# A change to a kernel

A Trainium2 kernel in Tile for eight cores. Each change is traced through the code before it is run; then its result is given, and at the end why.

## The reference

~~~python
import numpy as np
import jax
import jax.numpy as jnp
def _softmax(x, axis=-1):
    return jax.nn.softmax(x, axis=axis)
def _gelu(x):
    return jax.nn.gelu(x, approximate=True)
def _silu(x):
    return jax.nn.silu(x)
def _sigmoid(x):
    return jax.nn.sigmoid(x)
def _layernorm(x, axis=-1, eps=1e-05):
    m = jnp.mean(x, axis=axis, keepdims=True)
    v = jnp.var(x, axis=axis, keepdims=True)
    return (x - m) / jnp.sqrt(v + eps)
def _scatter_add(tgt, idx, src, axis=0):
    return tgt.at[idx].add(src)
def _segment_sum(src, seg, n):
    return jax.ops.segment_sum(src, seg, n)
kernel_name = 'mk_adj_resnorm_d1_adj_r2_649efa'
def setup_float32(seed: int=0):
    np.random.seed(seed)
    _w = jnp.asarray
    def _rec_inputs():
        import jax
        import jax.numpy as jnp
        _gk = jax.random.key(0)
        x = -0.000929 + 1 * jax.random.normal(jax.random.fold_in(_gk, 1), (8192, 128), jnp.float32)
        _w = (1.0 + jnp.arange(8192, dtype=jnp.float32)) ** (-0.5)
        _w = _w / _w.mean()
        _pij = jnp.clip(0.00195312 * _w[:, None] * _w[None, :], 0.0, 1.0)
        _a = jax.random.uniform(jax.random.fold_in(_gk, 2), (8192, 8192)) < _pij
        _af = _a.astype(jnp.float32)
        adj = _af
        return (x, adj)
    x, adj = _rec_inputs()
    def _L0_gnn_setup():
        import jax, jax.numpy as jnp
        import numpy as np
        N, IN_DIM, OUT_DIM, HEADS = (2048, 128, 128, 4)
        D_K = OUT_DIM // HEADS
        NEG_SLOPE = 0.2
        key = jax.random.key(0)
        k1, k2, k3, k4, k5 = jax.random.split(key, 5)
        H = jax.random.normal(k1, (N, IN_DIM), dtype=jnp.float32)
        A = jax.random.randint(k2, (N, N), 0, 2).astype(jnp.float32)
        W = jax.random.normal(k3, (OUT_DIM, IN_DIM), dtype=jnp.float32) * (1.0 / np.sqrt(IN_DIM))
        a_l = jax.random.normal(k4, (HEADS, D_K), dtype=jnp.float32) * 0.1
        a_r = jax.random.normal(k5, (HEADS, D_K), dtype=jnp.float32) * 0.1
        return {'H': H, 'A': A, 'W': W, 'a_l': a_l, 'a_r': a_r}
    _L0_gnn_all = _L0_gnn_setup()
    _L0_gnn_in = {k: v for k, v in _L0_gnn_all.items() if k in ('W', 'a_l', 'a_r')}
    del _L0_gnn_all
    return {'x': x, 'adj': adj, 'L0_gnn_W': _L0_gnn_in['W'], 'L0_gnn_a_l': _L0_gnn_in['a_l'], 'L0_gnn_a_r': _L0_gnn_in['a_r']}
def reference_float32(x, adj, L0_gnn_W, L0_gnn_a_l, L0_gnn_a_r):
    import jax
    import jax.numpy as jnp
    def _L0_gnn_ref(H, A, W, a_l, a_r):
        import jax, jax.numpy as jnp
        import numpy as np
        N, IN_DIM, OUT_DIM, HEADS = (2048, 128, 128, 4)
        D_K = OUT_DIM // HEADS
        NEG_SLOPE = 0.2
        n = H.shape[0]
        A_tilde = A + jnp.eye(n, dtype=A.dtype)
        mask = A_tilde > 0
        Wh = (H @ W.T).reshape(n, HEADS, D_K)
        score_l = jnp.einsum('nhd,hd->nh', Wh, a_l)
        score_r = jnp.einsum('nhd,hd->nh', Wh, a_r)
        e = score_l[:, :, None] + score_r.T[None, :, :]
        e = jnp.where(e >= 0, e, NEG_SLOPE * e)
        e = jnp.where(mask[:, None, :], e, -jnp.inf)
        alpha = jax.nn.softmax(e, axis=2)
        out = jnp.einsum('nhm,mhd->nhd', alpha, Wh).reshape(n, OUT_DIM)
        return jax.nn.elu(out)
    x = _layernorm(x + _L0_gnn_ref(x, adj, L0_gnn_W, L0_gnn_a_l, L0_gnn_a_r), axis=-1)
    return x
_drawn_inputs = setup_float32
def setup_float32(seed=0):
    import zlib
    import numpy as np
    out = dict(_drawn_inputs(seed))
    spreads = {}
    factors = {}
    for name, (base, spread) in spreads.items():
        noise = np.random.default_rng([zlib.crc32(name.encode()), seed]).standard_normal(out[name].shape)
        drawn = base * np.exp(spread * noise) if base else spread * noise
        out[name] = jnp.asarray(drawn.astype(out[name].dtype))
    for name, factor in factors.items():
        out[name] = (out[name] * factor).astype(out[name].dtype)
    return out
def setup_inputs():
    return {k: jnp.asarray(v).astype(jnp.bfloat16) for k, v in setup_float32(0).items()}
def reference(**inputs):
    out = reference_float32(**{k: v.astype(jnp.float32) for k, v in inputs.items()})
    return jax.tree.map(lambda v: v.astype(jnp.bfloat16), out)
~~~

## The kernel

This version passes the check below.

~~~python
from contextlib import ExitStack
import concourse.bass as bass
import concourse.tile as tile
from concourse import mybir
BF = mybir.dt.bfloat16
F32 = mybir.dt.float32
ALU = mybir.AluOpType
AF = mybir.ActivationFunctionType
PSUM = bass.MemoryType.PSUM
N = 8192
ROWS = 1024
NB = 8
H = 4
D = 32
DA = D + 1
BIG = 128.0
C_ROWS = 124
POOL_SHARE = 1.75
CHUNK = 13
KINDS = "DCDCDCDCDCDCD" * 5
NT = len(KINDS)
SHORT = 38
GROUPS = [(13 * q + a, 13 * q + b) for q in range(5) for a, b in ((0, 4), (4, 7), (7, 10), (10, 13))]
BUFS = {"raw": 10, "m": 6, "mc": 5, "pd": 4, "pp": 8, "pc": 10, "xt": 2, "w": 1}
def make_tiles():
    tiles = []
    j = 0
    for t, k in enumerate(KINDS):
        rows = C_ROWS if k == "C" else 128
        if t == SHORT:
            rows = N - sum(C_ROWS if q == "C" else 128 for q in KINDS) + 128
        tiles.append((j, rows))
        j += rows
    assert j == N and 0 < tiles[SHORT][1] <= 128 and KINDS[SHORT] == "D"
    return tiles
class Plan:
    LAT = 0.16
    def __init__(self, bufs, start):
        self.steps = []
        self.free = {k: [(0.0, i) for i in range(n)] for k, n in bufs.items()}
        self.start = start
    def add(self, eng, dur, due, deps, emit, acq=(), rel=(), ready=0.0, out_lat=None):
        s = dict(eng=eng, dur=dur, due=due, deps=[d for d in deps if d is not None], emit=emit,
                 acq=list(acq), rel=list(rel), ready=ready, end=None, lat=self.LAT if out_lat is None else out_lat)
        self.steps.append(s)
        return s
    def run(self):
        uses, held, freed = {}, {}, {}
        for s in self.steps:
            for key in s["rel"]:
                uses[key] = uses.get(key, 0) + 1
        engines = {}
        for i, s in enumerate(self.steps):
            s["n"] = i
            engines.setdefault(s["eng"], []).append(s)
        now = {e: self.start.get(e, 0.0) for e in engines}
        order = []
        left = len(self.steps)
        while left:
            e = min((e for e in engines if engines[e]), key=lambda q: now[q])
            t = now[e]
            best, soon = None, None
            for s in engines[e]:
                r = s["ready"]
                for d in s["deps"]:
                    if d["end"] is None:
                        r = None
                        break
                    r = max(r, d["end"] + (d["lat"] if d["eng"] != e else 0.0))
                if r is None:
                    continue
                for key in s["acq"]:
                    fl = self.free[key[0]]
                    if not fl:
                        r = None
                        break
                    r = max(r, min(fl)[0])
                if r is None:
                    continue
                if r <= t + 1e-9:
                    if best is None or (s["due"], s["n"]) < (best["due"], best["n"]):
                        best = s
                elif soon is None or r < soon:
                    soon = r
            if best is None:
                later = [now[q] for q in engines if q != e and engines[q] and now[q] > t]
                same = [q for q in engines if q != e and engines[q] and now[q] == t]
                nxt = min(later) if later else None
                if soon is not None:
                    nxt = soon if nxt is None else min(nxt, soon)
                if same and (nxt is None or True):
                    nxt = (t + 0.005) if nxt is None else min(nxt, t + 0.005)
                assert nxt is not None, "plan is stuck"
                assert t < 400, "plan is stuck"
                now[e] = max(nxt, t + 0.001)
                continue
            s = best
            for key in s["acq"]:
                fl = self.free[key[0]]
                b = min(fl)
                fl.remove(b)
                held[key] = b[1]
            s["begin"] = t
            s["end"] = now[e] = t + s["dur"]
            for key in s["rel"]:
                uses[key] -= 1
                freed[key] = max(freed.get(key, 0.0), s["end"])
                if uses[key] == 0:
                    self.free[key[0]].append((freed[key] + s["lat"], held[key]))
            engines[e].remove(s)
            order.append(s)
            left -= 1
        order.sort(key=lambda s: (s["begin"], s["n"]))
        self.held = held
        return order
def input_shard_spec():
    return {"adj": (("core_a", "core_b", "hbm"), None)}
def kernel(tc: tile.TileContext, ins: dict, outs: list) -> None:
    nc = tc.nc
    x, adj, W, a_l, a_r = (
        ins["x"], ins["adj"], ins["L0_gnn_W"], ins["L0_gnn_a_l"], ins["L0_gnn_a_r"],
    )
    out = outs[0]
    tiles = make_tiles()
    c_tiles = [t for t in range(NT) if KINDS[t] == "C"]
    c_index = {t: i for i, t in enumerate(c_tiles)}
    ET = mybir.EngineType
    with ExitStack() as es:
        cst = es.enter_context(tc.tile_pool(name="cst", bufs=1))
        psp = es.enter_context(tc.tile_pool(name="psp", bufs=1, space=PSUM))
        es.enter_context(
            tc.manual_schedule(engines={ET.PE, ET.Activation, ET.DVE, ET.Pool, ET.SP})
        )
        pid = nc.sync.partition_id()
        def ctile(shape, dt, name):
            return cst.tile(shape, dt, name=name)
        buf = {
            "raw": [ctile([128, ROWS], BF, f"raw{i}") for i in range(BUFS["raw"])],
            "m": [ctile([128, ROWS], BF, f"m{i}") for i in range(BUFS["m"])],
            "mc": [ctile([128, ROWS], BF, f"mc{i}") for i in range(BUFS["mc"])],
            "pd": [ctile([128, 3, ROWS], BF, f"pd{i}") for i in range(BUFS["pd"])],
            "pp": [ctile([128, ROWS], BF, f"pp{i}") for i in range(BUFS["pp"])],
            "pc": [ctile([128, ROWS], BF, f"pc{i}") for i in range(BUFS["pc"])],
            "xt": [psp.tile([128, ROWS], F32, name=f"xt{i}") for i in range(BUFS["xt"])],
            "w": [psp.tile([128, 512], F32, name=f"w{i}") for i in range(BUFS["w"])],
        }
        acc = [psp.tile([128, 512], F32, name=f"acc{b}") for b in range(3)]
        WT = ctile([128, 128], BF, "WT")
        xoT = ctile([128, ROWS], BF, "xoT")
        xT = ctile([128, N], BF, "xT")
        Wn = ctile([128, 128], BF, "Wn")
        acol = ctile([128, 2], BF, "acol")
        xown = ctile([128, NB, 128], BF, "xown")
        dgb = ctile([128, NB, 128], BF, "dgb")
        def load_x(q):
            nc.sync.dma_start_transpose(
                xT[:, q * 2048 : (q + 1) * 2048].rearrange("p (a f) -> p a f", a=1),
                x[q * 2048 : (q + 1) * 2048, :],
            )
        nc.scalar.dma_start(out=Wn[:], in_=W[:, :])
        nc.scalar.dma_start(out=acol[:, 0:1], in_=a_l[:, :].rearrange("h (d o) -> (h d) o", o=1))
        nc.gpsimd.dma_start(out=acol[:, 1:2], in_=a_r[:, :].rearrange("h (d o) -> (h d) o", o=1))
        nc.scalar.preload_act_table_set("natural_log_exp_and_others")
        load_x(0)
        nc.sync.dma_start_transpose(
            xoT[:].rearrange("p (a f) -> p a f", a=1), x[bass.ds(pid * ROWS, ROWS), :]
        )
        nc.sync.dma_start_transpose(WT[:].rearrange("p (a f) -> p a f", a=1), W[:, :])
        hm = ctile([128, H], F32, "hm")
        nc.vector.memset(hm[:], 0.0)
        for h in range(H):
            nc.vector.memset(hm[h * D : (h + 1) * D, h : h + 1], 1.0)
        epsc = ctile([128, 1], F32, "epsc")
        nc.vector.memset(epsc[:], 1e-5)
        ident = ctile([128, 128], BF, "ident")
        sel = ctile([128, H, 128], BF, "sel")
        nc.gpsimd.memset(sel[:], 0.0)
        nc.gpsimd.affine_select(
            out=sel[:], in_=sel[:], compare_op=ALU.not_equal, fill=1.0,
            base=-C_ROWS, pattern=[[-1, H], [0, 128]], channel_multiplier=1,
        )
        nc.gpsimd.affine_select(
            out=sel[:, :, 0:C_ROWS], in_=sel[:, :, 0:C_ROWS], compare_op=ALU.not_equal, fill=BIG,
            base=0, pattern=[[0, H], [-1, C_ROWS]], channel_multiplier=1,
        )
        nc.gpsimd.memset(ident[:], 0.0)
        nc.gpsimd.affine_select(
            out=ident[:], in_=ident[:], compare_op=ALU.not_equal, fill=1.0,
            base=0, pattern=[[-1, 128]], channel_multiplier=1,
        )
        Aext = ctile([128, 8], BF, "Aext")
        nc.vector.tensor_scalar(out=Aext[:, 0:4], in0=hm[:], scalar1=acol[:, 0:1], scalar2=None, op0=ALU.mult)
        nc.vector.tensor_scalar(out=Aext[:, 4:8], in0=hm[:], scalar1=acol[:, 1:2], scalar2=None, op0=ALU.mult)
        wv = buf["w"][0]
        nc.tensor.matmul(wv[:, 0:8], lhsT=Wn[:], rhs=Aext[:], start=True, stop=True)
        wlr = ctile([128, 8], BF, "wlr")
        nc.vector.tensor_copy(out=wlr[:], in_=wv[:, 0:8])
        wlrep = ctile([128, H, 128], BF, "wlrep")
        nc.vector.tensor_copy(
            out=wlrep[:], in_=wlr[:, 0:4].rearrange("p (h o) -> p h o", o=1).broadcast_to([128, H, 128])
        )
        Grow = ctile([H, ROWS], BF, "Grow")
        Gb = [ctile([128, ROWS], BF, f"Gb{h}") for h in range(H)]
        gp = buf["xt"][0]
        for u in range(2):
            us = slice(u * 512, (u + 1) * 512)
            nc.tensor.matmul(gp[0:H, us], lhsT=wlr[:, 0:4], rhs=xoT[:, us], start=True, stop=True)
        nc.scalar.activation(Grow[:], gp[0:H, :], AF.Exp, scale=0.8)
        def acc_mm(ib, c0, c1, lhsT, rhs):
            b, s = divmod(ib, 3)
            st = not started[b]
            started[b] = True
            nc.tensor.matmul(
                acc[b][:, s * H * DA + c0 : s * H * DA + c1], lhsT=lhsT, rhs=rhs,
                start=st, stop=True, skip_group_check=True,
            )
        started = [False] * 3
        plan = Plan(BUFS, {"SP": 3.8, "PE": 7.0, "ACT": 7.6, "DVE": 4.0, "POOL": 8.0})
        def place(key):
            return buf[key[0]][plan.held[key]]
        def add(*a, **k):
            return plan.add(*a, **k)
        X0, XO, WTT = 5.0, 6.0, 6.8
        c_step, d_step, t0 = 4.05, 3.65, 11.0
        due = {}
        nd = 0
        for t in range(NT):
            if KINDS[t] == "C":
                due[t] = t0 + c_step * c_index[t]
            else:
                due[t] = t0 + d_step * nd
                nd += 1
        raw = {}
        xq = {0: None}
        gfill = []
        for i in range(BUFS["mc"]):
            gfill.append(
                add("SP", 0.25, t0 - 9 + 0.1 * i, [], lambda i=i: nc.sync.dma_start(out=buf["mc"][i][C_ROWS:128, :], in_=Grow[:]),
                    ready=7.5, out_lat=2.0)
            )
        n_x = 1
        def load(t):
            j0 = tiles[t][0]
            nc.sync.dma_start_transpose(
                place(("raw", t))[:].rearrange("p (a f) -> p a f", a=1), adj[:, j0 : j0 + 128]
            )
        for t in range(NT):
            if n_x < 4 and tiles[t][0] + 2000 >= n_x * 2048 and t >= 3 * n_x:
                xq[n_x] = add("SP", 1.8, due[t] - 14.01, [], lambda q=n_x: load_x(q), out_lat=2.0)
                n_x += 1
            raw[t] = add("SP", 0.9, due[t] - 14.0, [], lambda t=t: load(t), acq=[("raw", t)], out_lat=2.0)
        def xdep(t):
            return xq[min(3, (tiles[t][0] + 127) // 2048)]
        g_done = []
        for h in range(H):
            def g_mm(h=h):
                g = place(("xt", f"g{h}"))
                for u in range(2):
                    us = slice(u * 512, (u + 1) * 512)
                    nc.tensor.matmul(g[:, us], lhsT=wlrep[:, h, :], rhs=xoT[:, us], start=True, stop=True)
            def g_act(h=h):
                nc.scalar.activation(Gb[h][:], place(("xt", f"g{h}"))[:], AF.Exp, scale=0.8)
            s = add("PE", 0.86, h * 0.01, [], g_mm, acq=[("xt", f"g{h}")], ready=XO)
            g_done.append(add("ACT", 0.92, h * 0.01, [s], g_act, rel=[("xt", f"g{h}")]))
        TH, NTH, F1, F2 = {}, {}, {}, {}
        V1 = [ctile([128, hi - lo, H, DA], BF, f"V1_{g}") for g, (lo, hi) in enumerate(GROUPS)]
        V2 = [
            ctile([128, len([t for t in range(lo, hi) if KINDS[t] == "C"]), H, DA], BF, f"V2_{g}")
            for g, (lo, hi) in enumerate(GROUPS)
        ]
        group_of = {t: g for g, (lo, hi) in enumerate(GROUPS) for t in range(lo, hi)}
        th_ok, f1_ok, f2_ok, nth_ok = {}, {}, {}, {}
        for c in range(NT // CHUNK):
            lo, hi = c * CHUNK, (c + 1) * CHUNK
            n = CHUNK * H
            for dct, nm in ((TH, "TH"), (NTH, "NTH"), (F1, "F1"), (F2, "F2")):
                dct[c] = ctile([128, n], F32, f"{nm}{c}")
            w = ("w", f"s{c}")
            dl = due[lo] - 8.0 if c else 0.005
            def sc_mm(lo=lo, hi=hi, w=w):
                rp = place(w)
                for t in range(lo, hi):
                    j0 = tiles[t][0]
                    nc.tensor.matmul(
                        rp[:, (t - lo) * H : (t - lo + 1) * H], lhsT=xT[:, j0 : j0 + 128], rhs=wlr[:, 4:8],
                        start=True, stop=True, skip_group_check=True,
                    )
            def sc_act(dst, scale, c=c, n=n, w=w):
                nc.scalar.activation(dst[c][:], place(w)[:, 0:n], AF.Exp, scale=scale)
            s = add("PE", 0.5, dl, [xdep(hi - 1)], sc_mm, acq=[w], ready=X0)
            th_ok[c] = add("ACT", 0.25, dl, [s], lambda f=sc_act: f(TH, -0.8), rel=[w])
            f1_ok[c] = add("ACT", 0.25, dl, [s], lambda f=sc_act: f(F1, 1.0), rel=[w])
            f2_ok[c] = add("ACT", 0.25, dl, [s], lambda f=sc_act: f(F2, 0.2), rel=[w])
            nth_ok[c] = add(
                "DVE", 0.08, dl, [th_ok[c]],
                lambda c=c: nc.vector.tensor_scalar(
                    out=NTH[c][:], in0=TH[c][:], scalar1=-1.0, scalar2=-BIG, op0=ALU.mult, op1=ALU.add
                ),
            )
        def per_tile(dct, t):
            c = t // CHUNK
            return dct[c], (t - c * CHUNK) * H
        v_ok = {}
        for g, (lo, hi) in enumerate(GROUPS):
            n = hi - lo
            c = lo // CHUNK
            w = ("w", f"v{g}")
            cs = [t for t in range(lo, hi) if KINDS[t] == "C"]
            a, b = cs[0] - lo, cs[-1] - lo + 1
            dl = due[lo] - 4.0 if g else 0.02
            def v_mm(lo=lo, hi=hi, w=w):
                vp = place(w)
                for t in range(lo, hi):
                    j0 = tiles[t][0]
                    nc.tensor.matmul(
                        vp[:, (t - lo) * 128 : (t - lo + 1) * 128], lhsT=xT[:, j0 : j0 + 128], rhs=WT[:],
                        start=True, stop=True, skip_group_check=True,
                    )
            def fcol(dct, lo=lo, n=n):
                f, o = per_tile(dct, lo)
                return f[:, o : o + n * H].rearrange("p (t h o) -> p t h o", h=H, o=1)
            def vsrc(w=w, n=n):
                return place(w)[:, 0 : n * 128].rearrange("p (t h d) -> p t h d", h=H, d=D)
            def v_den(g=g, a=a, b=b, fcol=fcol):
                nc.gpsimd.tensor_copy(out=V1[g][:, :, :, D : D + 1], in_=fcol(F1))
                nc.gpsimd.tensor_copy(out=V2[g][:, :, :, D : D + 1], in_=fcol(F2)[:, a:b:2])
            def v1_mul(g=g, n=n, fcol=fcol, vsrc=vsrc):
                nc.vector.tensor_tensor(
                    out=V1[g][:, :, :, 0:D], in0=vsrc(), in1=fcol(F1).broadcast_to([128, n, H, D]), op=ALU.mult
                )
            def v2_mul(g=g, a=a, b=b, k=len(cs), fcol=fcol, vsrc=vsrc):
                nc.vector.tensor_tensor(
                    out=V2[g][:, :, :, 0:D], in0=vsrc()[:, a:b:2],
                    in1=fcol(F2)[:, a:b:2].broadcast_to([128, k, H, D]), op=ALU.mult,
                )
            s = add("PE", 0.06 * n, dl, [xdep(hi - 1)], v_mm, acq=[w], ready=WTT)
            s0 = add("POOL", 0.35, dl, [f1_ok[c], f2_ok[c]], v_den)
            s1 = add("DVE", 0.07 + 0.135 * n, dl, [s, f1_ok[c]], v1_mul, rel=[w])
            s2 = add("DVE", 0.07 + 0.135 * len(cs), dl, [s, f2_ok[c]], v2_mul, rel=[w])
            v_ok[g] = [s0, s1, s2]
        def product(t, src, h):
            rows = tiles[t][1]
            g = group_of[t]
            p, o = src()
            for ib in range(NB):
                sl = slice(ib * 128, (ib + 1) * 128)
                pv = p[0:rows, sl] if o is None else p[0:rows, o, sl]
                acc_mm(ib, h * DA, (h + 1) * DA, pv, V1[g][0:rows, t - GROUPS[g][0], h, :])
        def c_tile(t):
            rows = tiles[t][1]
            g = group_of[t]
            c = t // CHUNK
            mk = ("mc", t)
            def mask():
                nc.vector.tensor_scalar(
                    out=place(mk)[0:rows, :], in0=place(("raw", t))[0:rows, :], scalar1=0.0, scalar2=None,
                    op0=ALU.is_gt,
                )
            def mterm():
                vv = V2[g][0:rows, c_index[t] - c_index[[q for q in range(*GROUPS[g]) if KINDS[q] == "C"][0]]]
                for ib in range(NB):
                    acc_mm(
                        ib, 0, H * DA, place(mk)[0:rows, ib * 128 : (ib + 1) * 128], vv.rearrange("p h d -> p (h d)")
                    )
            m = add("DVE", 0.345, due[t] - 6.0, [raw[t]] + gfill, mask, acq=[mk], rel=[("raw", t)])
            for h in range(H):
                xk, pk = ("xt", f"x{t}.{h}"), ("pc", f"{t}.{h}")
                def xmm(h=h, xk=xk):
                    for u in range(2):
                        us = slice(u * 512, (u + 1) * 512)
                        nc.tensor.matmul(
                            place(xk)[:, us], lhsT=sel[:, h, :], rhs=place(mk)[:, us], start=True, stop=True
                        )
                def xact(h=h, xk=xk, pk=pk):
                    nth, o = per_tile(NTH, t)
                    nc.scalar.activation(
                        place(pk)[0:rows, :], place(xk)[0:rows, :], AF.Relu, bias=nth[0:rows, o + h : o + h + 1]
                    )
                s = add("PE", 0.44, due[t] + h - 6.0, [m], xmm, acq=[xk], rel=[mk])
                s = add("ACT", 1.0, due[t] + h, [s, nth_ok[c]], xact, acq=[pk], rel=[xk])
                add("PE", 0.23, due[t] + h + 2.0, [s] + v_ok[g], lambda h=h, pk=pk: product(t, lambda: (place(pk), None), h),
                    rel=[pk])
            add("PE", 0.46, due[t] + 3.0, [m] + v_ok[g], mterm, rel=[mk])
        n_pool = 0
        def d_tile(t, n):
            nonlocal n_pool
            rows = tiles[t][1]
            g = group_of[t]
            c = t // CHUNK
            mk = ("m", t)
            npool = min(2, max(1, int(round((n + 1) * POOL_SHARE)) - n_pool))
            n_pool += npool
            nv = H - npool
            def mask():
                nc.vector.tensor_scalar(
                    out=place(mk)[0:rows, :], in0=place(("raw", t))[0:rows, :], scalar1=0.0, scalar2=None,
                    op0=ALU.is_gt,
                )
            def grow(dst, h):
                th, o = per_tile(TH, t)
                nc.vector.tensor_scalar(
                    out=dst, in0=Gb[h][0:rows, :], scalar1=th[0:rows, o + h : o + h + 1], scalar2=None, op0=ALU.max
                )
            m = add("DVE", 0.345, due[t] - 1.5, [raw[t]], mask, acq=[mk], rel=[("raw", t)])
            for h in range(npool):
                pk = ("pp", f"{t}.{h}")
                s = add("DVE", 0.4, due[t] - 1.0 + 0.01 * h, [g_done[h], th_ok[c]],
                        lambda h=h, pk=pk: grow(place(pk)[0:rows, :], h), acq=[pk])
                s = add("POOL", 2.09, due[t] + h, [s, m],
                        lambda pk=pk: nc.gpsimd.tensor_tensor(
                            out=place(pk)[0:rows, :], in0=place(pk)[0:rows, :], in1=place(mk)[0:rows, :], op=ALU.mult
                        ), rel=[mk])
                add("PE", 0.23, due[t] + 4.0 + 2 * h, [s] + v_ok[g],
                    lambda h=h, pk=pk: product(t, lambda: (place(pk), None), h), rel=[pk])
            dk = ("pd", t)
            last = []
            for k in range(nv):
                h = npool + k
                last.append(
                    add("DVE", 0.4, due[t] - 0.5 + 0.01 * k, [g_done[h], th_ok[c]],
                        lambda h=h, k=k: grow(place(dk)[0:rows, k, :], h), acq=[dk] if k == 0 else [])
                    if k == 0 else
                    add("DVE", 0.4, due[t] - 0.5 + 0.01 * k, [g_done[h], th_ok[c], last[0]],
                        lambda h=h, k=k: grow(place(dk)[0:rows, k, :], h))
                )
            def mul():
                nc.vector.tensor_tensor(
                    out=place(dk)[0:rows, 0:nv, :], in0=place(dk)[0:rows, 0:nv, :],
                    in1=place(mk)[0:rows].rearrange("p (a f) -> p a f", a=1).broadcast_to([rows, nv, ROWS]),
                    op=ALU.mult,
                )
            s = add("DVE", 0.06 + 0.54 * nv, due[t] - 0.4, last + [m], mul, rel=[mk])
            for k in range(nv):
                h = npool + k
                add("PE", 0.23, due[t] + 3.0 + 0.1 * k, [s] + v_ok[g],
                    lambda h=h, k=k: product(t, lambda: (place(dk), k), h), rel=[dk])
        nd = 0
        for t in range(NT):
            if KINDS[t] == "C":
                c_tile(t)
            else:
                d_tile(t, nd)
                nd += 1
        dgm = ctile([128, NB, 128], BF, "dgm")
        dcol = ctile([128, NB], F32, "dcol")
        dlt = ctile([128, NB], F32, "dlt")
        dpos = ctile([128, NB], F32, "dpos")
        dG = ctile([128, NB, H], F32, "dG")
        dT = ctile([128, NB, H], F32, "dT")
        dF = ctile([128, NB, H], F32, "dF")
        dv = ctile([128, NB, H, DA], BF, "dv")
        DD = 60.0
        def own_loads():
            nc.sync.dma_start(
                out=xown[:], in_=x[bass.ds(pid * ROWS, ROWS), :].rearrange("(b p) f -> p b f", p=128)
            )
            for ib in range(NB):
                nc.sync.dma_start(
                    out=dgb[:, ib, :],
                    in_=adj[ib * 128 : (ib + 1) * 128, bass.ds(pid * ROWS + ib * 128, 128)],
                )
        def diag_delta():
            nc.vector.tensor_tensor(
                out=dgm[:], in0=dgb[:],
                in1=ident[:].rearrange("p (a f) -> p a f", a=1).broadcast_to([128, NB, 128]), op=ALU.mult,
            )
            nc.vector.tensor_reduce(out=dcol[:], in_=dgm[:], op=ALU.add, axis=mybir.AxisListType.X)
            nc.vector.tensor_scalar(out=dlt[:], in0=dcol[:], scalar1=-1.0, scalar2=None, op0=ALU.is_gt)
            nc.vector.tensor_scalar(out=dpos[:], in0=dcol[:], scalar1=0.0, scalar2=None, op0=ALU.is_gt)
            nc.vector.tensor_tensor(out=dlt[:], in0=dlt[:], in1=dpos[:], op=ALU.subtract)
        def own_scores():
            lrp = place(("w", "own"))
            for ib in range(NB):
                nc.tensor.matmul(
                    lrp[:, ib * 8 : ib * 8 + 8], lhsT=xoT[:, ib * 128 : (ib + 1) * 128], rhs=wlr[:],
                    start=True, stop=True, skip_group_check=True,
                )
        def own_exp():
            lr = place(("w", "own"))[:, 0:64].rearrange("p (b c) -> p b c", c=8)
            nc.scalar.activation(dG[:], lr[:, :, 0:4], AF.Exp, scale=0.8)
            nc.scalar.activation(dT[:], lr[:, :, 4:8], AF.Exp, scale=-0.8)
            nc.scalar.activation(dF[:], lr[:, :, 4:8], AF.Exp)
        def own_weight():
            nc.vector.tensor_tensor(out=dG[:], in0=dG[:], in1=dT[:], op=ALU.max)
            nc.vector.tensor_tensor(out=dG[:], in0=dG[:], in1=dF[:], op=ALU.mult)
            nc.vector.tensor_tensor(
                out=dG[:], in0=dG[:],
                in1=dlt[:].rearrange("p (b o) -> p b o", o=1).broadcast_to([128, NB, H]), op=ALU.mult,
            )
            nc.vector.tensor_copy(
                out=dv[:, :, :, D : D + 1], in_=dG[:].rearrange("p b (h o) -> p b h o", o=1)
            )
        def own_wh(q):
            for k in range(4):
                ib = q * 4 + k
                nc.tensor.matmul(
                    place(("w", f"own{q}"))[:, k * 128 : (k + 1) * 128], lhsT=xoT[:, ib * 128 : (ib + 1) * 128],
                    rhs=WT[:], start=True, stop=True, skip_group_check=True,
                )
        def own_dv(q):
            nc.vector.tensor_tensor(
                out=dv[:, q * 4 : q * 4 + 4, :, 0:D],
                in0=place(("w", f"own{q}"))[:].rearrange("p (b h d) -> p b h d", b=4, h=H),
                in1=dG[:, q * 4 : q * 4 + 4, :].rearrange("p b (h o) -> p b h o", o=1).broadcast_to([128, 4, H, D]),
                op=ALU.mult,
            )
        def own_add():
            for ib in range(NB):
                acc_mm(ib, 0, H * DA, ident[:], dv[:, ib].rearrange("p h d -> p (h d)"))
        s = add("SP", 1.2, DD - 25, [], own_loads, ready=DD - 25, out_lat=2.5)
        s_d = add("DVE", 2.1, DD - 8, [s], diag_delta)
        s = add("PE", 0.3, DD - 8, [], own_scores, acq=[("w", "own")], ready=DD - 14)
        s = add("ACT", 0.75, DD - 7, [s], own_exp, rel=[("w", "own")])
        s_w = add("DVE", 0.35, DD - 3, [s, s_d], own_weight)
        own = []
        for q in range(2):
            s = add("PE", 0.24, DD + 3 * q, [s_w], lambda q=q: own_wh(q), acq=[("w", f"own{q}")])
            own.append(add("DVE", 0.61, DD + 3 * q, [s], lambda q=q: own_dv(q), rel=[("w", f"own{q}")]))
        add("PE", 0.46, DD + 6, own, own_add)
        order = plan.run()
        for s in order:
            s["emit"]()
        fin = es.enter_context(tc.tile_pool(name="fin", bufs=1))
        o = fin.tile([128, NB, H, D], F32, name="o")
        rec = fin.tile([128, NB, H], F32, name="rec")
        for b in range(3):
            nb = min(3, NB - b * 3)
            av = acc[b][:, 0 : nb * H * DA].rearrange("p (s h d) -> p s h d", s=nb, h=H)
            nc.vector.reciprocal(
                out=rec[:, b * 3 : b * 3 + nb, :], in_=av[:, :, :, D : D + 1].rearrange("p s h o -> p s (h o)")
            )
            nc.vector.tensor_tensor(
                out=o[:, b * 3 : b * 3 + nb], in0=av[:, :, :, 0:D],
                in1=rec[:, b * 3 : b * 3 + nb, :].rearrange("p s (h o) -> p s h o", o=1).broadcast_to([128, nb, H, D]),
                op=ALU.mult,
            )
        of = o[:].rearrange("p b h d -> p (b h d)")
        mn = fin.tile([128, NB * 128], F32, name="mn")
        ex = fin.tile([128, NB * 128], F32, name="ex")
        yy = fin.tile([128, NB, 128], F32, name="yy")
        yf = yy[:].rearrange("p b f -> p (b f)")
        nc.vector.tensor_scalar(out=mn[:], in0=of, scalar1=0.0, scalar2=None, op0=ALU.min)
        nc.scalar.activation(ex[:], mn[:], AF.Exp)
        nc.vector.scalar_tensor_tensor(
            out=yf, in0=of, scalar=0.0, in1=xown[:].rearrange("p b f -> p (b f)"), op0=ALU.max, op1=ALU.add
        )
        nc.vector.tensor_tensor(out=yf, in0=yf, in1=ex[:], op=ALU.add)
        st = fin.tile([128, NB, 6], F32, name="st")
        mv = fin.tile([128, NB, 2], F32, name="mv")
        for ib in range(NB):
            nc.vector.bn_stats(out=st[:, ib, :], in_=yy[:, ib, :])
            nc.vector.bn_aggr(out=mv[:, ib, :], in_=st[:, ib, :])
        rstd = fin.tile([128, NB], F32, name="rstd")
        nc.scalar.activation(
            rstd[:], mv[:, :, 1:2].rearrange("p b o -> p (b o)"), AF.Ln, bias=epsc[:, 0:1]
        )
        nc.scalar.activation(rstd[:], rstd[:], AF.Exp, scale=-0.5)
        res = fin.tile([128, NB, 128], BF, name="res")
        for ib in range(NB):
            nc.vector.tensor_scalar(
                out=res[:, ib, :], in0=yy[:, ib, :], scalar1=mv[:, ib, 0:1], scalar2=rstd[:, ib : ib + 1],
                op0=ALU.subtract, op1=ALU.mult,
            )
        every = fin.tile([128, 8, NB * 128], BF, name="every")
        with tc.collective(replica_groups=[list(range(8))], shared_outs=[every[:]], sems=1) as cc:
            (recv,) = cc.sems
            inc = cc.remote_dma_broadcast_einops(
                every[:], res[:].rearrange("p b f -> p (b f)"), remote_sem=recv, repeat="R p f -> S p R f"
            )
            cc.wait_inc(recv, 16, acquire=[every[:]])
        ov = out[:, :].rearrange("(r b p) f -> p r b f", r=8, p=128)
        for r in range(8):
            eng = nc.sync if r % 2 == 0 else nc.scalar
            eng.dma_start(out=ov[:, r], in_=every[:, r, :].rearrange("p (b f) -> p b f", f=128))
~~~

## The check

Each version is built for the chip and then run in the instruction-level simulator with its race detector on. The run must end, and the outputs must be finite and agree with the reference within bounds. A version can fail by a data race, a semaphore race, a deadlock, NaN or inf, wrong values, a read of memory that it has not written, or a refusal by the build. The simulator fills memory that was never written with NaN and refuses most reads of bytes that still belong to an earlier tile. Tile gives a tile its slot at its first write; tiles of one tag take their slots in the order in which the code first writes them, while other ready work may be reordered; a deadlock over slots is found when the kernel is built. The race detector takes semaphore waits and drains, with what follows from them, as order. Queue order serves between TensorE's matmuls and transposes, except in the row-tile case below; on another engine it does not order a compute instruction's write after an earlier compute instruction's read, whatever the distance. It also counts as data races, when nothing orders them, two engines on one PSUM bank and 32-partition quadrant, reads included; two matmuls from different row tiles of one tiling mode into one bank and quadrant; and two Pool instructions in which different Q7 cores both read or both write the same 16 partitions, the cores being counted from each operand's start partition. A wait on an engine's compute instruction covers its earlier compute instructions. Most reads of SBUF or PSUM bytes last written under another tensor's name are refused, padding included.

## Change 1, to the kernel above

~~~diff
--- before.py
+++ after.py
@@ -2,6 +2,7 @@
 import concourse.bass as bass
 import concourse.tile as tile
 from concourse import mybir
+from concourse.libnrt import PhysicalAddress, get_dma_mask_from_physical, logical_to_physical_core_id
 BF = mybir.dt.bfloat16
 F32 = mybir.dt.float32
 ALU = mybir.AluOpType
@@ -15,11 +16,10 @@
 DA = D + 1
 BIG = 128.0
 C_ROWS = 124
-POOL_SHARE = 1.75
+POOL_SHARE = 1.85
 CHUNK = 13
-KINDS = "DCDCDCDCDCDCD" * 5
+KINDS = "DC" * 32 + "D"
 NT = len(KINDS)
-SHORT = 38
 GROUPS = [(13 * q + a, 13 * q + b) for q in range(5) for a, b in ((0, 4), (4, 7), (7, 10), (10, 13))]
 BUFS = {"raw": 10, "m": 6, "mc": 5, "pd": 4, "pp": 8, "pc": 10, "xt": 2, "w": 1}
 def make_tiles():
@@ -27,11 +27,9 @@
     j = 0
     for t, k in enumerate(KINDS):
         rows = C_ROWS if k == "C" else 128
-        if t == SHORT:
-            rows = N - sum(C_ROWS if q == "C" else 128 for q in KINDS) + 128
         tiles.append((j, rows))
         j += rows
-    assert j == N and 0 < tiles[SHORT][1] <= 128 and KINDS[SHORT] == "D"
+    assert j == N
     return tiles
 class Plan:
     LAT = 0.16
@@ -151,7 +149,6 @@
         Wn = ctile([128, 128], BF, "Wn")
         acol = ctile([128, 2], BF, "acol")
         xown = ctile([128, NB, 128], BF, "xown")
-        dgb = ctile([128, NB, 128], BF, "dgb")
         def load_x(q):
             nc.sync.dma_start_transpose(
                 xT[:, q * 2048 : (q + 1) * 2048].rearrange("p (a f) -> p a f", a=1),
@@ -262,18 +259,18 @@
                 nc.scalar.activation(Gb[h][:], place(("xt", f"g{h}"))[:], AF.Exp, scale=0.8)
             s = add("PE", 0.86, h * 0.01, [], g_mm, acq=[("xt", f"g{h}")], ready=XO)
             g_done.append(add("ACT", 0.92, h * 0.01, [s], g_act, rel=[("xt", f"g{h}")]))
-        TH, NTH, F1, F2 = {}, {}, {}, {}
+        TH, NTH, F1 = {}, {}, {}
         V1 = [ctile([128, hi - lo, H, DA], BF, f"V1_{g}") for g, (lo, hi) in enumerate(GROUPS)]
         V2 = [
             ctile([128, len([t for t in range(lo, hi) if KINDS[t] == "C"]), H, DA], BF, f"V2_{g}")
             for g, (lo, hi) in enumerate(GROUPS)
         ]
         group_of = {t: g for g, (lo, hi) in enumerate(GROUPS) for t in range(lo, hi)}
-        th_ok, f1_ok, f2_ok, nth_ok = {}, {}, {}, {}
+        th_ok, f1_ok, nth_ok = {}, {}, {}
         for c in range(NT // CHUNK):
             lo, hi = c * CHUNK, (c + 1) * CHUNK
             n = CHUNK * H
-            for dct, nm in ((TH, "TH"), (NTH, "NTH"), (F1, "F1"), (F2, "F2")):
+            for dct, nm in ((TH, "TH"), (NTH, "NTH"), (F1, "F1")):
                 dct[c] = ctile([128, n], F32, f"{nm}{c}")
             w = ("w", f"s{c}")
             dl = due[lo] - 8.0 if c else 0.005
@@ -290,7 +287,6 @@
             s = add("PE", 0.5, dl, [xdep(hi - 1)], sc_mm, acq=[w], ready=X0)
             th_ok[c] = add("ACT", 0.25, dl, [s], lambda f=sc_act: f(TH, -0.8), rel=[w])
             f1_ok[c] = add("ACT", 0.25, dl, [s], lambda f=sc_act: f(F1, 1.0), rel=[w])
-            f2_ok[c] = add("ACT", 0.25, dl, [s], lambda f=sc_act: f(F2, 0.2), rel=[w])
             nth_ok[c] = add(
                 "DVE", 0.08, dl, [th_ok[c]],
                 lambda c=c: nc.vector.tensor_scalar(
@@ -323,20 +319,19 @@
                 return place(w)[:, 0 : n * 128].rearrange("p (t h d) -> p t h d", h=H, d=D)
             def v_den(g=g, a=a, b=b, fcol=fcol):
                 nc.gpsimd.tensor_copy(out=V1[g][:, :, :, D : D + 1], in_=fcol(F1))
-                nc.gpsimd.tensor_copy(out=V2[g][:, :, :, D : D + 1], in_=fcol(F2)[:, a:b:2])
             def v1_mul(g=g, n=n, fcol=fcol, vsrc=vsrc):
                 nc.vector.tensor_tensor(
                     out=V1[g][:, :, :, 0:D], in0=vsrc(), in1=fcol(F1).broadcast_to([128, n, H, D]), op=ALU.mult
                 )
-            def v2_mul(g=g, a=a, b=b, k=len(cs), fcol=fcol, vsrc=vsrc):
+            def v2_mul(g=g, a=a, b=b, k=len(cs), fcol=fcol):
                 nc.vector.tensor_tensor(
-                    out=V2[g][:, :, :, 0:D], in0=vsrc()[:, a:b:2],
-                    in1=fcol(F2)[:, a:b:2].broadcast_to([128, k, H, D]), op=ALU.mult,
+                    out=V2[g][:], in0=V1[g][:, a:b:2], in1=fcol(TH)[:, a:b:2].broadcast_to([128, k, H, DA]),
+                    op=ALU.mult,
                 )
             s = add("PE", 0.06 * n, dl, [xdep(hi - 1)], v_mm, acq=[w], ready=WTT)
-            s0 = add("POOL", 0.35, dl, [f1_ok[c], f2_ok[c]], v_den)
+            s0 = add("POOL", 0.15, dl, [f1_ok[c]], v_den)
             s1 = add("DVE", 0.07 + 0.135 * n, dl, [s, f1_ok[c]], v1_mul, rel=[w])
-            s2 = add("DVE", 0.07 + 0.135 * len(cs), dl, [s, f2_ok[c]], v2_mul, rel=[w])
+            s2 = add("DVE", 0.07 + 0.135 * len(cs), dl + 0.3, [s0, s1, th_ok[c]], v2_mul)
             v_ok[g] = [s0, s1, s2]
         def product(t, src, h):
             rows = tiles[t][1]
@@ -441,8 +436,7 @@
             else:
                 d_tile(t, nd)
                 nd += 1
-        dgm = ctile([128, NB, 128], BF, "dgm")
-        dcol = ctile([128, NB], F32, "dcol")
+        dcol = ctile([128, NB], BF, "dcol")
         dlt = ctile([128, NB], F32, "dlt")
         dpos = ctile([128, NB], F32, "dpos")
         dG = ctile([128, NB, H], F32, "dG")
@@ -454,17 +448,13 @@
             nc.sync.dma_start(
                 out=xown[:], in_=x[bass.ds(pid * ROWS, ROWS), :].rearrange("(b p) f -> p b f", p=128)
             )
+            flat = adj[:, :].flatten()
             for ib in range(NB):
                 nc.sync.dma_start(
-                    out=dgb[:, ib, :],
-                    in_=adj[ib * 128 : (ib + 1) * 128, bass.ds(pid * ROWS + ib * 128, 128)],
+                    out=dcol[:, ib : ib + 1],
+                    in_=flat[bass.ds(pid * ROWS + ib * 128 * (N + 1), 128, N + 1)].rearrange("(p o) -> p o", o=1),
                 )
         def diag_delta():
-            nc.vector.tensor_tensor(
-                out=dgm[:], in0=dgb[:],
-                in1=ident[:].rearrange("p (a f) -> p a f", a=1).broadcast_to([128, NB, 128]), op=ALU.mult,
-            )
-            nc.vector.tensor_reduce(out=dcol[:], in_=dgm[:], op=ALU.add, axis=mybir.AxisListType.X)
             nc.vector.tensor_scalar(out=dlt[:], in0=dcol[:], scalar1=-1.0, scalar2=None, op0=ALU.is_gt)
             nc.vector.tensor_scalar(out=dpos[:], in0=dcol[:], scalar1=0.0, scalar2=None, op0=ALU.is_gt)
             nc.vector.tensor_tensor(out=dlt[:], in0=dlt[:], in1=dpos[:], op=ALU.subtract)
@@ -508,7 +498,7 @@
             for ib in range(NB):
                 acc_mm(ib, 0, H * DA, ident[:], dv[:, ib].rearrange("p h d -> p (h d)"))
         s = add("SP", 1.2, DD - 25, [], own_loads, ready=DD - 25, out_lat=2.5)
-        s_d = add("DVE", 2.1, DD - 8, [s], diag_delta)
+        s_d = add("DVE", 0.3, DD - 8, [s], diag_delta)
         s = add("PE", 0.3, DD - 8, [], own_scores, acq=[("w", "own")], ready=DD - 14)
         s = add("ACT", 0.75, DD - 7, [s], own_exp, rel=[("w", "own")])
         s_w = add("DVE", 0.35, DD - 3, [s, s_d], own_weight)
@@ -521,54 +511,69 @@
         for s in order:
             s["emit"]()
         fin = es.enter_context(tc.tile_pool(name="fin", bufs=1))
-        o = fin.tile([128, NB, H, D], F32, name="o")
-        rec = fin.tile([128, NB, H], F32, name="rec")
+        drp = es.enter_context(tc.tile_pool(name="drp", bufs=1, space=bass.MemoryType.DRAM))
+        gath = [drp.tile([8, nb, 128, 128], BF, name=f"gath{b}") for b, nb in enumerate((3, 3, 2))]
+        res = [fin.tile([128, nb, 128], BF, name=f"res{b}") for b, nb in enumerate((3, 3, 2))]
         for b in range(3):
             nb = min(3, NB - b * 3)
             av = acc[b][:, 0 : nb * H * DA].rearrange("p (s h d) -> p s h d", s=nb, h=H)
-            nc.vector.reciprocal(
-                out=rec[:, b * 3 : b * 3 + nb, :], in_=av[:, :, :, D : D + 1].rearrange("p s h o -> p s (h o)")
-            )
+            o = fin.tile([128, nb, H, D], F32, name=f"o{b}")
+            rec = fin.tile([128, nb, H], F32, name=f"rec{b}")
+            ex = fin.tile([128, nb * 128], F32, name=f"ex{b}")
+            yy = fin.tile([128, nb, 128], F32, name=f"yy{b}")
+            yf = yy[:].rearrange("p b f -> p (b f)")
+            of = o[:].rearrange("p b h d -> p (b h d)")
+            st = fin.tile([128, nb, 6], F32, name=f"st{b}")
+            mv = fin.tile([128, nb, 2], F32, name=f"mv{b}")
+            rstd = fin.tile([128, nb], F32, name=f"rstd{b}")
+            nbias = fin.tile([128, nb], F32, name=f"nbias{b}")
+            nc.vector.reciprocal(out=rec[:], in_=av[:, :, :, D : D + 1].rearrange("p s h o -> p s (h o)"))
             nc.vector.tensor_tensor(
-                out=o[:, b * 3 : b * 3 + nb], in0=av[:, :, :, 0:D],
-                in1=rec[:, b * 3 : b * 3 + nb, :].rearrange("p s (h o) -> p s h o", o=1).broadcast_to([128, nb, H, D]),
-                op=ALU.mult,
-            )
-        of = o[:].rearrange("p b h d -> p (b h d)")
-        mn = fin.tile([128, NB * 128], F32, name="mn")
-        ex = fin.tile([128, NB * 128], F32, name="ex")
-        yy = fin.tile([128, NB, 128], F32, name="yy")
-        yf = yy[:].rearrange("p b f -> p (b f)")
-        nc.vector.tensor_scalar(out=mn[:], in0=of, scalar1=0.0, scalar2=None, op0=ALU.min)
-        nc.scalar.activation(ex[:], mn[:], AF.Exp)
-        nc.vector.scalar_tensor_tensor(
-            out=yf, in0=of, scalar=0.0, in1=xown[:].rearrange("p b f -> p (b f)"), op0=ALU.max, op1=ALU.add
-        )
-        nc.vector.tensor_tensor(out=yf, in0=yf, in1=ex[:], op=ALU.add)
-        st = fin.tile([128, NB, 6], F32, name="st")
-        mv = fin.tile([128, NB, 2], F32, name="mv")
-        for ib in range(NB):
-            nc.vector.bn_stats(out=st[:, ib, :], in_=yy[:, ib, :])
-            nc.vector.bn_aggr(out=mv[:, ib, :], in_=st[:, ib, :])
-        rstd = fin.tile([128, NB], F32, name="rstd")
-        nc.scalar.activation(
-            rstd[:], mv[:, :, 1:2].rearrange("p b o -> p (b o)"), AF.Ln, bias=epsc[:, 0:1]
-        )
-        nc.scalar.activation(rstd[:], rstd[:], AF.Exp, scale=-0.5)
-        res = fin.tile([128, NB, 128], BF, name="res")
-        for ib in range(NB):
-            nc.vector.tensor_scalar(
-                out=res[:, ib, :], in0=yy[:, ib, :], scalar1=mv[:, ib, 0:1], scalar2=rstd[:, ib : ib + 1],
-                op0=ALU.subtract, op1=ALU.mult,
-            )
-        every = fin.tile([128, 8, NB * 128], BF, name="every")
-        with tc.collective(replica_groups=[list(range(8))], shared_outs=[every[:]], sems=1) as cc:
-            (recv,) = cc.sems
-            inc = cc.remote_dma_broadcast_einops(
-                every[:], res[:].rearrange("p b f -> p (b f)"), remote_sem=recv, repeat="R p f -> S p R f"
-            )
-            cc.wait_inc(recv, 16, acquire=[every[:]])
-        ov = out[:, :].rearrange("(r b p) f -> p r b f", r=8, p=128)
-        for r in range(8):
-            eng = nc.sync if r % 2 == 0 else nc.scalar
-            eng.dma_start(out=ov[:, r], in_=every[:, r, :].rearrange("p (b f) -> p b f", f=128))
+                out=o[:], in0=av[:, :, :, 0:D],
+                in1=rec[:].rearrange("p s (h o) -> p s h o", o=1).broadcast_to([128, nb, H, D]), op=ALU.mult,
+            )
+            nc.scalar.activation(ex[:], of, AF.Exp)
+            nc.vector.scalar_tensor_tensor(
+                out=yf, in0=of, scalar=0.0, in1=xown[:, b * 3 : b * 3 + nb].rearrange("p b f -> p (b f)"),
+                op0=ALU.max, op1=ALU.add,
+            )
+            nc.vector.scalar_tensor_tensor(out=yf, in0=ex[:], scalar=1.0, in1=yf, op0=ALU.min, op1=ALU.add)
+            for k in range(nb):
+                nc.vector.bn_stats(out=st[:, k, :], in_=yy[:, k, :])
+            for k in range(nb):
+                nc.vector.bn_aggr(out=mv[:, k, :], in_=st[:, k, :])
+            nc.scalar.activation(
+                rstd[:], mv[:, :, 1:2].rearrange("p b o -> p (b o)"), AF.Ln, bias=epsc[:, 0:1]
+            )
+            nc.scalar.activation(rstd[:], rstd[:], AF.Exp, scale=-0.5)
+            nc.vector.scalar_tensor_tensor(
+                out=nbias[:], in0=mv[:, :, 0:1].rearrange("p b o -> p (b o)"), scalar=-1.0, in1=rstd[:],
+                op0=ALU.mult, op1=ALU.mult,
+            )
+            for k in range(nb):
+                nc.scalar.activation(
+                    res[b][:, k, :], yy[:, k, :], AF.Identity, bias=nbias[:, k : k + 1], scale=rstd[:, k : k + 1]
+                )
+        with tc.collective(replica_groups=[list(range(8))], shared_outs=[g[:] for g in gath], sems=3) as cc:
+            for arm in tc.SwitchCoreId([ET.Pool], n=256):
+                me = arm.logical % 8
+                root = logical_to_physical_core_id(arm.logical - me, arm.node_id_4, trn_type="TRN2")
+                pa = PhysicalAddress.from_phys(root)
+                mask = get_dma_mask_from_physical(arm.pa.phys, root)
+                total = 0
+                for r in range(8):
+                    peer = logical_to_physical_core_id(arm.logical - me + r, arm.node_id_4, trn_type="TRN2")
+                    total += bin(get_dma_mask_from_physical(peer, root)).count("1")
+                for b in range(3):
+                    cc.remote_dma(
+                        gath[b][me].rearrange("s p f -> p s f"), res[b][:], remote_sem=cc.sems[b],
+                        pid=pa.pnc, routing_id=pa.rid, dma_engine_mask=mask,
+                    )
+                if me == 0:
+                    for b in range(3):
+                        cc.wait_inc(cc.sems[b], total, acquire=[gath[b][:]])
+        ov = out[:, :].rearrange("(r b p) f -> r b (p f)", r=8, p=128)
+        for b, nb in enumerate((3, 3, 2)):
+            nc.sync.dma_start(
+                out=ov[:, 3 * b : 3 * b + nb], in_=gath[b][:].rearrange("r b p f -> r b (p f)")
+            )
~~~

### Trace

1. Inventory, in diff order.
- Import of physical-address helpers.
- `POOL_SHARE` 1.85, `KINDS = "DC" * 32 + "D"`, `SHORT` removed.
- `dgb`, `dgm` and `F2` removed; `dcol` becomes BF.
- `v_den` writes only the V1 column; `v2_mul` now reads `V1` and `TH` instead of PSUM bank `w`, and no longer releases `w`.
- Diagonal read by eight strided DMAs.
- Epilogue split per `acc` bank, with a new ELU form and an ACT normalisation.
- SBUF `every` replaced by three DRAM tiles `gath`, a gather with three semaphores, and stores from DRAM.

2. Tiling. 33 D × 128 = 4224 and 32 C × 124 = 3968, together 8192, so `assert j == N` holds. NT = 65 = 5 × 13. The last tile is t=64, a D at j=8064, and `adj[:, j0 : j0 + 128]` ends at 8192. The last C, t=63, starts at 7940 and ends its load at 8068. Every slice is inside.

3. Groups, now that odd q start with C. (0,4): cs = 1,3, a=1, b=4, k=2. (13,17): cs = 13,15, a=0, b=3, k=2. (20,23): cs = 21, k=1. (62,65): cs = 63, a=1, b=2, k=1. No group lacks a C, so `cs[0]` exists. The stride `a:b:2` picks exactly the C tiles, and V2 has the same count. `mterm` indexes from the group's first C, which matches. V2 grows by two slots of 264 bytes per partition, less than what was removed.

4. Pool share. n=0 gives round(1.85)=2; n=1 gives round(3.7)-2=2; n=2 gives round(5.55)-4=2; n=3 gives round(7.4)-6=1. The clamp keeps npool at 1 or 2, so nv is 2 or 3 and fits `pd`'s three slots. `pp` keys are released by `product` after Pool and DVE steps.

5. Can the planner stick or reuse `w` early? V1's product `s1` is now the sole releaser, and `v2_mul` does not touch `w`. The score bank is released by TH and F1, both counted in `uses`. Every later acquire needs a free entry, and emission follows `begin`. The xt holder waits for pc, pc for a product, and the product for `v_ok`, which needs `w` and x loads but no xt: no cycle in that chain. x quarters 1 to 3 are all entered, because j+2000 passes 2048, 4096 and 6144 well before the last tile.

6. V2's value. V1 = Wh·exp(s) with the denominator column exp(s), and TH = exp(-0.8 s). The product is exp(0.2 s)·Wh, the former F2 form, denominator included because the output is the whole `V2[g][:]`. `[s0, s1, th_ok[c]]` covers the Pool-written column, the DVE-written columns and ACT's TH. Shapes are [128,k,33] by head on all operands, with both inputs in SBUF starting at partition 0. The C product is relu(G-TH)·V1 + m·TH·V1, the wanted max(G,TH)·F1. Rounding V1 to bf16 before the multiply adds only small error.

7. Diagonal. The local shard is 1024 × 8192, so row i has its diagonal at i·8192 + pid·1024 + i. The code starts at `pid * ROWS + ib * 128 * (N + 1)` with step 8193. For pid 7, ib 7, p 127: 7168 + 1023·8193 = 8388607, the final element of 8388608. It is exact. How the builder bounds a register-based stepped slice is not printed. All eight columns of `dcol` are written before `diag_delta`, which is tied to the load step. Removing the mask multiply leaves `ident` still used by `own_add`.

8. Epilogue for bank 0, 1 and 2 with nb = 3, 3, 2. Each allocates its own `o{b}`, `ex{b}` and so on, written before being read. `ex` = exp(o), then min(ex,1) + max(o,0) + x, which is ELU plus 1. Does the missing -1 matter? Layernorm subtracts the row mean, so the constant vanishes. Overflow would need o above about 88; o is a weighted average of Wh entries of order one. `nbias` = -mean·rstd, and ACT computes rstd·y + nbias. The in-place `yf` read and write is elementwise. The Trainium skill lists identity as a cheap filler in every activation table set, so no wrong-table result arises there. `res[b]` is written for all nb slots. Each `acc` read waits on the preceding TensorE writes under Tile's tracking.

9. Send layout. `gath[b][me].rearrange("s p f -> p s f")` is [128,nb,128], equal to `res[b]`. The store reads r, b, (p f) into `out` rows r·1024 + b·128 + p with b from 3·b to 3·b+nb. The order is right, and bands 0-2, 3-5 and 6-7 cover all eight. DRAM is a legal DMA source and destination.

10. Counts. Each `cc.sems[b]` at the root receives eight sends, one from each core, and `total` adds the popcount of the mask for each peer. Each sender uses the same helper with its own physical id. Three semaphores keep the three bands apart, so an increment for band 1 cannot satisfy band 0's wait. How `remote_dma` counts per mask bit is not printed. Cores other than the root neither receive increments nor wait, so they cannot hang here.

11. Who writes `gath` before the stores? On the root, all eight cores, covered by `acquire=[gath[b][:]]`. On cores 1 to 7 every send goes to `pa = PhysicalAddress.from_phys(root)`, so their own `gath` receives nothing, yet `nc.sync.dma_start(out=ov..., in_=gath[b][:]...)` runs on them too. Those copies read NaN fill. Does that reach the check? No output shard spec exists, so `out` is one whole tensor, complete on the root; whether the other cores' copies are compared, or a plain DMA copy of unwritten DRAM is refused, is not shown. This is the main open risk.

12. Ordering of readiness and of transposes. The remote writes start after `res`, which depends on every accumulation and therefore on all transposed loads of that core; a peer's transposes may still be running. The `tc.collective` scope with `shared_outs` is the only line that could hold a sender back, and its signals are not printed. The Trainium skill describes remote writes as dangerous beside a crossbar transpose when they close a cycle; here all data writes lead to one root, so they alone form no ring of cores.

13. Weighing. Tiling, V2, diagonal and epilogue all close. The riskiest new access is the unconditional store from `gath` on non-root cores, which would give NaN or an unwritten read if it counts. On the root, `cc.wait_inc(cc.sems[b], total, acquire=[gath[b][:]])` closes it. With the output taken as the root's whole tensor, the forecast is a narrow pass.

Verdict before the run: it passes the check (chance of passing: 60 in 100).

### Result

The version produced NaN or inf.

~~~text
concourse.bass_interp.WorkerFailure: Worker process crashed during simulation: 3 (exit code 1), 4 (exit code 1), 5 (exit code 1), 6 (exit code 1), 7 (exit code 1), 8 (exit code 1)
Worker 3 raised bass_rust.NonfiniteError: gath0_3616 has 393216 nan elements, 100%
(The other workers' errors are in this exception's `raised`, and on stderr.)
~~~

## Trying a fix

Step 11 found it: the unconditional stores read `gath[0]` on cores the root-only sends never reach. `gath0_3616` counts 8 · 3 · 128 · 128 = 393216 NaN, 100%. Worker 3's error alone is printed. Every core stores `out`, so every core needs all three bands; a guarded store leaves seven unwritten.

~~~diff
--- before.py
+++ after.py
@@ -512,6 +512,5 @@
             s["emit"]()
         fin = es.enter_context(tc.tile_pool(name="fin", bufs=1))
-        drp = es.enter_context(tc.tile_pool(name="drp", bufs=1, space=bass.MemoryType.DRAM))
-        gath = [drp.tile([8, nb, 128, 128], BF, name=f"gath{b}") for b, nb in enumerate((3, 3, 2))]
+        gath = [fin.tile([128, 8, nb * 128], BF, name=f"gath{b}") for b, nb in enumerate((3, 3, 2))]
         res = [fin.tile([128, nb, 128], BF, name=f"res{b}") for b, nb in enumerate((3, 3, 2))]
         for b in range(3):
@@ -556,24 +555,16 @@
                 )
         with tc.collective(replica_groups=[list(range(8))], shared_outs=[g[:] for g in gath], sems=3) as cc:
-            for arm in tc.SwitchCoreId([ET.Pool], n=256):
-                me = arm.logical % 8
-                root = logical_to_physical_core_id(arm.logical - me, arm.node_id_4, trn_type="TRN2")
-                pa = PhysicalAddress.from_phys(root)
-                mask = get_dma_mask_from_physical(arm.pa.phys, root)
-                total = 0
-                for r in range(8):
-                    peer = logical_to_physical_core_id(arm.logical - me + r, arm.node_id_4, trn_type="TRN2")
-                    total += bin(get_dma_mask_from_physical(peer, root)).count("1")
-                for b in range(3):
-                    cc.remote_dma(
-                        gath[b][me].rearrange("s p f -> p s f"), res[b][:], remote_sem=cc.sems[b],
-                        pid=pa.pnc, routing_id=pa.rid, dma_engine_mask=mask,
-                    )
-                if me == 0:
-                    for b in range(3):
-                        cc.wait_inc(cc.sems[b], total, acquire=[gath[b][:]])
-        ov = out[:, :].rearrange("(r b p) f -> r b (p f)", r=8, p=128)
+            for b in range(3):
+                cc.remote_dma_broadcast_einops(
+                    gath[b][:], res[b][:].rearrange("p b f -> p (b f)"), remote_sem=cc.sems[b],
+                    repeat="R p f -> S p R f",
+                )
+            for b in range(3):
+                cc.wait_inc(cc.sems[b], 16, acquire=[gath[b][:]])
+        ov = out[:, :].rearrange("(r b p) f -> p r b f", r=8, p=128)
         for b, nb in enumerate((3, 3, 2)):
-            nc.sync.dma_start(
-                out=ov[:, 3 * b : 3 * b + nb], in_=gath[b][:].rearrange("r b p f -> r b (p f)")
-            )
+            for r in range(8):
+                eng = nc.sync if r % 2 == 0 else nc.scalar
+                eng.dma_start(
+                    out=ov[:, r, 3 * b : 3 * b + nb], in_=gath[b][:, r, :].rearrange("p (b f) -> p b f", f=128)
+                )
~~~

Each core now receives eight slices per band: eight senders adding 2 give 16 on that band's semaphore, and `acquire` holds its stores. The three SBUF tiles take 16 KiB per partition, as `every` did, while `dgb` and `dgm` are gone. The form of the broadcast is that of the passing version; three in one collective is new. The stepped diagonal load and the new epilogue may still hide a fault, but they recount correctly. Chance of passing: 79 in 100.

The patched version passed the check.

The run confirms that the patched version passes, not run on a chip. The patch cures the fault: every core's bands are filled before its stores. It gives up the root-only gather and the DRAM tiles; the three bands and semaphores stay. "so every core needs all three bands" goes too far: each core must fill whatever it reads, or not read it. That non-root outputs count is not shown. No hunk was tested alone.

## Why change 1 failed

The check's own text decides: memory that was never written holds NaN, and a read of it, as of `gath0` here, fails a version. A count declared in the root's arm orders later reads and moves no data; the join pads the other arms, so their reads go ahead. Before the change, `every` was filled on each core by a broadcast.

On a chip, likely and not run, the non-root stores would copy leftover bytes without an error; the code does not print whether `out` is shared.

The trace in hindsight. Step 11 found the fault exactly: "their own `gath` receives nothing", yet the store "runs on them too". It then left open whether the NaN counts. The check's text settles that: NaN or inf or an unwritten read fails a version. The root's complete `out` cannot excuse the other cores' reads.

Step 13 is right that `cc.wait_inc(cc.sems[b], total, acquire=[gath[b][:]])` closes the read on the root, but that line stands under `if me == 0:` and brings no data to any other core. The step named the risk and then forecast a pass by taking only the root's output to count, without a line for it.

Step 10 says that the other cores do not wait. Their reads after the join do take the largest count over the arms, but the join pads it, so the conclusion of no hang stands for another reason. The recounted tiling, group, Pool-share and diagonal numbers in steps 2, 3, 4 and 7 are right.

To carry over. When a broadcast to all cores becomes a gather to one root, list for every other core who writes each receive buffer, and let a core read such a buffer only where something has filled it on that core.
